# A change to a kernel

A Trainium2 kernel in raw Bass. Each change is traced through the code before it is run; then its result is given, and at the end why.

## The inputs

From the reference program:

~~~python
kernel_name = 'mk_gnn_preln_d2_gnn_r8_4cfd62'
~~~

The reference program's inputs, by name, type and shape:

~~~text
x: float32 [6250, 128]
src: int32 [200000]
dst: int32 [200000]
edge_attr_64: float32 [200000, 64]
edge_weight: float32 [200000]
L0_gnn_We1: float32 [64, 128]
L0_gnn_be1: float32 [128]
L0_gnn_We2: float32 [128, 128]
L0_gnn_be2: float32 [128]
L0_gnn_Wt: float32 [1, 128]
L0_gnn_bt: float32 [128]
L0_gnn_Wn1: float32 [256, 128]
L0_gnn_bn1: float32 [128]
L0_gnn_Wn2: float32 [128, 128]
L0_gnn_bn2: float32 [128]
L1_gnn_W1: float32 [128, 128]
L1_gnn_b1: float32 [128]
L1_gnn_W2: float32 [128, 128]
L1_gnn_b2: float32 [128]
~~~

## The kernel

This version passes the check below. Parts that the changes do not touch are left out, as marked.

~~~python
from contextlib import ExitStack
import concourse.bass as bass
from concourse import mybir
F32 = mybir.dt.float32
F32R = mybir.dt.float32r
BF16 = mybir.dt.bfloat16
F16 = mybir.dt.float16
I32 = mybir.dt.int32
ALU = mybir.AluOpType
ACT = mybir.ActivationFunctionType
AX = mybir.AxisListType
P = 128
D = 128
K_EDGE = 64
N_NODES = 6250
N_EDGES = 200000
EPS = 1e-5
NT = -(-N_NODES // P)
GT = 7
NG = NT // GT
N_PAD = NT * P
assert NG * GT == NT
TB = 4
BLK = TB * P
RING = 4
NPAIR = -(-N_EDGES // (2 * BLK * RING)) * RING
NBODY = NPAIR // RING
NB = 2 * NPAIR
NTILE = NB * TB
E_PAD = NTILE * P
W_LOG2 = 6
W = 1 << W_LOG2
ACC = N_PAD + W
NBP = 98
NBJ = NB // NBP
assert NBP * NBJ == NB
MAX_SWEEPS = N_PAD // W + 1
FULL_TILES = N_EDGES // P
TAIL = N_EDGES % P
assert TAIL in (0, 32, 64, 96)
CW = 10
TP = NT + NT % 2
CK = CW * TP
VTS = (6, 6, 4, 4)
VT1 = 4
VH = max(VTS) // 2
VH1 = VT1 // 2
CB = 12
LC = NBODY - 1
NW0 = RING * LC
NLB = NW0 // CB
NSTEP = NLB // 2
LBODY = 2 * NSTEP - 1
NWIN = NW0 + CB * NSTEP
NWG = 3
NH = NWIN // NWG
NWE = NW0 // NH
CSUM = CW * NT
C_NODES = NWIN * CW
assert NLB * CB == NW0 and 2 * NSTEP == NLB and NWG * NH == NWIN and NWE * NH == NW0 and NWG == NWE + 1 and NH <= P and CK <= 512 and LBODY + 1 < NBODY
assert len(VTS) == RING
ROUND = 1.5 * 2.0 ** 23
VISIT = 2048
MAX_VISITS = -(-NTILE // min(min(VTS), VT1))
assert all(v % 2 == 0 for v in VTS + (VT1,)) and NTILE < VISIT and VISIT * (NTILE + 1) < 2 ** 24
SLOTS = ((), (), (0, 1, 2), (3, 4, 5), (6, 7), (), (8, 9), (10, 11))
assert sum(SLOTS, ()) == tuple(range(CB))
NP3 = 3
NSLOT = 4
def gnn_program(nc, x, ea, ew, src, src_tiles, dst_tiles, dst_blocks, We1, be1, We2, be2, Wt, bt, Wn1, bn1, Wn2, bn2,
                W1, b1, W2, b2, out):
    ctx = ExitStack()
    with ctx:
        def sb(name, shape, dt=F32):
            return ctx.enter_context(nc.sbuf_tensor(name, shape, dt))
        def sem(name):
            return ctx.enter_context(nc.semaphore(name))
        def dram(name, shape, dt=F32):
            return nc.dram_tensor(name, shape, dt, kind="Internal").ap()
# ... lines 80 to 110 left out
        iota_s = sb("iota_s", [P, W])
        EC = E_PAD // P
        CROW = CB * CW
        VP = max(max(VTS), VT1)
# ... lines 115 to 123 left out
        at = sum(sizes) + 2 * BLK
        src_i = arena[:, at:at + NTILE].bitcast(I32)
        count_stages = [arena[:, at + i * CSUM:at + (i + 1) * CSUM] for i in (0, 1)]
        KEYS = 2 * (NTILE + VP)
        nodes_flat = nodes[:, :, :].rearrange("p t d -> p (t d)")
        keys0, keys1 = nodes_flat[:, 0:KEYS], arena[:, 0:KEYS]
        (src_b0, key0), (src_b1, key1) = ([k[:, i * (NTILE + VP):(i + 1) * (NTILE + VP)] for i in range(2)]
                                          for k in (keys0, keys1))
        def one_hot_tiles(words, n):
            keys_at = n * P // 2
            return (words[:, 0:keys_at].bitcast(BF16).rearrange("p (t c) -> p t c", t=n),
                    words[:, keys_at:keys_at + n * CK // 2].bitcast(BF16).rearrange("p (t c) -> p t c", t=n))
# ... lines 136 to 138 left out
        at = KEYS
# ... lines 140 to 142 left out
        hot_src1, hot_key1 = one_hot_tiles(arena[:, at:], 2 * VH1)
# ... lines 144 to 164 left out
        RROW = RING * 2 * TB * D
# ... lines 166 to 169 left out
        rows1 = big[:, :].bitcast(BF16).rearrange("p (u q t i d) -> p u q t i d", u=RING, q=2, t=TB, i=NP3)
        PARTS = NSLOT * GT * D * NP3 // 2
        parts = big[:, 0:PARTS].bitcast(BF16).rearrange("p (s t i d) -> p s t i d", s=NSLOT, t=GT, i=NP3)
        ef = sb("ef", [P, 2, BLK])
        hot = sb("hot", [P, 2, 2, TB, W], F32R)
        hot_words = hot[:, :, :, :, :].rearrange("p m q t w -> p (m q t w)")
        efs = [ef, arena[:, sum(sizes):sum(sizes) + 2 * BLK].rearrange("p (q c) -> p q c", q=2)]
        assert RING % 2 == 0
        GE = 5
        EARLY, LATE = slice(0, GE * GT), slice(GE * GT, NT)
        lefts = [a[:, 0:GT * D].rearrange("p (t d) -> p t d", t=GT) for a in
                 (ef[:, :, :].rearrange("p q c -> p (q c)"), hot_words.bitcast(F32))]
        h_stages = [big[:, i * GT * D:(i + 1) * GT * D].rearrange("p (t d) -> p t d", t=GT) for i in (0, 1)]
        biases = [big[:, i * GT * D:(i + 1) * GT * D].rearrange("p (t d) -> p t d", t=GT) for i in range(4)]
        assert 4 * GT * D <= RROW
        half_at = RROW + 2 * TB * D - GT * D
# ... lines 186 to 193 left out
        tile_up_late = own_at[:, 2 * NTILE:3 * NTILE]
        assert 3 * NTILE <= CB * CSUM
        meets, firsts = (nodes_flat[:, i * NTILE:(i + 1) * NTILE] for i in (2, 3))
        assert 4 * NTILE <= NT * D and NTILE == EC
        hot_sum = sb("hot_sum", [P, 2, 2, W], F32R)
        cand_row, span_row = hot_words[0:1, 0:NB].bitcast(F32), hot_words[0:1, NB:2 * NB].bitcast(I32)
        hot1 = hot[:, 0, 0, :, :].rearrange("p t w -> p (t w)").bitcast(BF16).rearrange("p (q t w) -> p q t w", q=2, t=TB)
        BANK = 512
        ps = ctx.enter_context(nc.psum_tensor("ps", [P, 8 * BANK], F32))
        p_hid = [ps[:, q * BANK:(q + 1) * BANK] for q in (0, 1)]
        p_ef = [ps[:, q * BANK:(q + 1) * BANK] for q in (3, 4)]
        p_pre = [ps[:, q * BANK:(q + 1) * BANK] for q in (5, 6)]
        p_hid2, p_ef2, p_pre2 = (ps[:, q * BANK:(q + 2) * BANK] for q in (0, 3, 5))
        p_agg = ps[:, 7 * BANK:7 * BANK + 4 * W].rearrange("p (q s w) -> p q s w", q=2, s=2)
        p_iota = ps[:, 7 * BANK + 4 * W:7 * BANK + 5 * W]
        p_c = [ps[:, q * BANK:q * BANK + CK] for q in (0, 1)]
        p_c0 = ps[:, 2 * BANK:2 * BANK + CK]
        p_stored, p_own = (ps[:, q * BANK:q * BANK + CROW] for q in (2, 3))
        p_turn, p_prod = ([ps[:, q * BANK:q * BANK + GT * D].rearrange("p (t d) -> p t d", t=GT) for q in pair]
                          for pair in ((0, 4), (2, 6)))
        ident = sb("ident", [P, P])
        x_loaded = [sem(f"x_loaded{g}") for g in range(NG)]
# ... lines 216 to 267 left out
        turned1 = sem("turned1")
        acc1_made = sem("acc1_made")
        idx1_loaded = [sem(f"idx1_loaded{u}") for u in range(RING)]
        gathered1 = [[sem(f"gathered1{u}{q}") for q in (0, 1)] for u in range(RING)]
        slot1_free = sem("slot1_free")
        hot1_made = sem("hot1_made")
        acc1_added = sem("acc1_added")
        tile_ends_loaded = sem("tile_ends_loaded")
        tile_up_made = sem("tile_up_made")
        win_made = sem("win_made")
        win_stored = sem("win_stored")
        win_loaded = sem("win_loaded")
        late_win_loaded = sem("late_win_loaded")
        late_ends_loaded = sem("late_ends_loaded")
        src_loaded = sem("src_loaded")
        c_hot = sem("c_hot")
        c_hot_free = sem("c_hot_free")
        c_built = sem("c_built")
        c_moved = sem("c_moved")
        c_stored = [sem(f"c_stored{i}") for i in (0, 1)]
# ... lines 288 to 290 left out
        rows_added = sem("rows_added")
# ... lines 292 to 301 left out
        N_PARAMS = 14
        block = ctx.enter_context(nc.Block())
        def load_params(engine):
            return (engine.value_load(params[0:1, 0:1], min_val=1, max_val=MAX_SWEEPS),
                    engine.value_load(params[0:1, 1:2], min_val=0, max_val=NBODY - LBODY - 1),
                    engine.value_load(params[0:1, 2:3], min_val=LBODY + 1, max_val=MAX_SWEEPS * NBODY),
                    engine.value_load(params[0:1, 3:4], min_val=LBODY + 1, max_val=NBODY))
        def body_at(start, b):
            return nc.s_assert_within(start + b, 0, NBODY - 1,
                                      skip_runtime_bounds_check_because="b ends at NBODY - start")
        def early_group(b, u):
            return b + (u * LC - 1) if u else LC - b
        def load_sums(engine, at):
            engine.dma_start(stored_sums.rearrange("p i a n -> p i (a n)"),
                             counts_d[bass.ds(at, CB), :, :].rearrange("w p c -> p w c")).then_inc(sums_loaded, 16)
        def group(ap, g):
            return ap[:, bass.ds(g * GT, GT)]
        def acc_group(g, which=0):
            v = acc[:, which, 0:N_PAD].rearrange("f (p t) -> f t p", t=NT)
            return v[:, bass.ds(g * GT, GT), :]
        @block.sync
        def _(sp):
# ... lines 324 to 327 left out
            sp.dma_start(wn1a[:, :], Wn1[0:D, :]).then_inc(wn1a_loaded, 16)
            sp.dma_start(bn1_r[:, :], bn1.rearrange("(a d) -> a d", a=1).to_broadcast([P, D])).then_inc(bn1_loaded, 16)
            sp.dma_start(dst_b, dst_blocks).then_inc(dst_loaded, 16)
            sp.dma_start(dst_t[:, :], dst_tiles).then_inc(dst_tiles_loaded, 16)
            for to, of in ((wn1b, Wn1[D:2 * D, :]), (we2, We2), (wn2, Wn2), (w1, W1), (w2, W2)):
                sp.dma_start(to[:, :], of).then_inc(params_loaded, 16)
            for q in (0, 1):
                sp.dma_start(we1[q * K_EDGE:(q + 1) * K_EDGE, :], We1).then_inc(params_loaded, 16)
# ... lines 336 to 338 left out
            for to, b in ((bn2_r, bn2), (b2_r, b2)):
                sp.dma_start(to[:, :], b.rearrange("(a d) -> a d", a=1).to_broadcast([P, D])).then_inc(params_loaded, 16)
            sp.dma_start(src_i, src_tiles).then_inc(src_loaded, 16)
            ew_v = ew.rearrange("p c -> (p c)").rearrange("(n c) -> n c", c=2 * BLK)
# ... lines 343 to 368 left out
            great_one = great_d.rearrange("(a n) -> a n", a=1)
            sp.dma_start(great_all[:, :], great_one.to_broadcast([P, NB])).then_inc(base_loaded, 16)
            sp.dma_start(base_all[:, :], one_row.to_broadcast([P, NB])).then_inc(base_loaded, 16)
            t0 = table0.rearrange("(p t) d -> p t d", t=NT)
            with sp.Fori(0, NG) as g:
# ... lines 374 to 392 left out
            for i in (0, 1):
                sp.wait_ge(c_stored[i], 16 + 16 * (NW0 // 2))
            load_sums(sp, 0)
            for u in range(RING):
# ... lines 397 to 403 left out
            for g in range(NG):
                sp.wait_ge(parts_made, g + 1)
                sp.dma_start(t1[:, g * GT:(g + 1) * GT, :], parts[:, g % NSLOT].rearrange("p t i d -> p t (i d)"))\
                  .then_inc(table1_stored[g % NSLOT], 16)
            def load_indices(b, u, done):
                for q in (0, 1):
                    sp.wait_ge(gathered1[u][q], done * (16 * TB))
                pair = body_at(start, b) * RING + u
                sp.dma_start(idx[:, u, :], src[bass.ds(pair, 1), :, :].rearrange("a p t -> p (a t)"))\
                  .then_inc(idx1_loaded[u], 16)
# ... lines 414 to 435 left out
        def _(pool):
# ... lines 437 to 456 left out
            def gather_block(table, to, u, q, landed):
                for t in range(TB):
                    at = q * TB + t
                    pool.indirect_dma_start(
                        to(u, q, t), None, table,
                        bass.IndirectOffsetOnAxis(ap=idx[:, u, at:at + 1], axis=0))\
                        .then_inc(landed[u][q], 16)
            def gather_pair(table, to, u, landed):
                for q in (0, 1):
                    gather_block(table, to, u, q, landed)
            def to_rows(u, q, t):
                return rows[:, u, q, t, :]
            def to_rows1(u, q, t):
                return rows1[:, u, q, t].rearrange("p i d -> p (i d)")
# ... lines 471 to 474 left out
            def gather_body(b, free=False):
                for u in range(RING):
                    pool.wait_ge(pre_made, b * (2 * RING) + (2 * u + 2 - 2 * RING))
                    pool.wait_ge(idx_loaded[u], b * 16 + 16)
                    if not free:
                        pool.wait_ge(ef_mm, b * (2 * RING) + 2 * u)
                    pool.sem_inc(pairs_begun, 1)
                    gather_block(table0, to_rows, u, 0, gathered)
                    if not free:
                        pool.wait_ge(agg_mm, b * RING + (u - 2))
                    pool.sem_inc(pairs_begun, 1)
                    gather_block(table0, to_rows, u, 1, gathered)
# ... lines 487 to 508 left out
            with pool.Fori(0, total) as b:
                for u in range(RING):
                    pool.wait_ge(slot1_free, b * RING + u + 1)
                    pool.wait_ge(idx1_loaded[u], b * 16 + 16)
                    pool.sem_inc(pairs_begun, 1)
                    gather_pair(table1, to_rows1, u, gathered1)
        @block.scalar
        def _(act):
            def root(which, tiles):
                act.wait_ge(var_made, which)
                act.activation(var[:, tiles], var[:, tiles], ACT.Sqrt).then_inc(root_made, 1)
# ... lines 520 to 529 left out
            def hidden(n, first):
                act.wait_ge(hid_mm, n + 2)
                if not first:
                    act.wait_ge(ef_mm, n)
                act.activation(hid[:, :, :].rearrange("p q c -> p (q c)"), p_hid2, ACT.Relu, bias=be1_c).then_inc(hid_made, 2)
            def weight(b, u):
                act.wait_ge(ew_loaded[u], b * 16 + 16)
                v = tw[:, u, :, :].rearrange("p q c -> p (q c)")
                act.activation(v, v, ACT.Sigmoid, bias=bt_c, scale=wt_c).then_inc(tw_made, 2)
            def message(n, m):
                act.wait_ge(pre_made, n + 2)
                v = msg[:, m, :, :, :].rearrange("p q t d -> p (q t d)")
                act.activation(v, v, ACT.Relu).then_inc(msg_made, 2)
            def pair_step(b, u, since):
                n = b * (2 * RING) + 2 * u
                hidden(n, since == 0)
                weight(b, u)
                if since >= 2:
                    message(n - 4, u % 2)
            def pass_entries(begin, end, loaded):
                act.wait_ge(win_made, end)
                for h in range(begin, end):
                    act.dma_start(win_d[h * NH:(h + 1) * NH].rearrange("(p a) -> p a", a=1), win_i[0:NH, h:h + 1])\
                       .then_inc(win_stored, 16)
                act.wait_ge(win_stored, 16 * end)
                act.dma_start(win_row[:, begin * NH:end * NH], win_d[begin * NH:end * NH].rearrange("(a n) -> a n", a=1))\
                   .then_inc(loaded, 16)
            def store_counts(b, u):
                n = b * RING + (u - RING)
                act.wait_ge(c_built, n + 1)
                act.wait_ge(c_stored[u % 2], b * 32 + (u // 2 * 16 - 16))
                act.activation(count_stages[u % 2].rearrange("p (a n) -> p n a", n=CW),
                               p_c0.rearrange("p (n a) -> p n a", a=TP)[:, :, 0:NT], ACT.Copy).then_inc(c_moved, 1)
                act.wait_ge(c_moved, n + 2)
                act.dma_start(counts_d[bass.ds(early_group(b, u), 1), :, :].rearrange("a p c -> p (a c)"), count_stages[u % 2])\
                   .then_inc(c_stored[u % 2], 16)
# ... lines 566 to 591 left out
            for g in range(NG):
                if g >= 2:
                    act.wait_ge(upd_mm, g - 1)
                act.activation(stages[g % 2], acc_group(g), ACT.Copy).then_inc(acc_staged, 1)
            root(2, EARLY)
            act.wait_ge(stats_made, 2)
# ... lines 598 to 611 left out
                    act.wait_ge(upd_mm, NG)
                if g >= NSLOT:
                    act.wait_ge(table1_stored[g % NSLOT], 16 * (g // NSLOT))
                act.wait_ge(normed1, g + 1)
                act.activation(parts[:, g % NSLOT, :, 0, :], nodes[:, g * GT:(g + 1) * GT, :], ACT.Copy)\
                   .then_inc(parts_first, 1)
            pass_entries(NWE, NWG, late_win_loaded)
            def move_counts(k, which):
                for i in which:
                    act.wait_ge(c_built, k * CB + (NW0 + i + 1))
                    act.activation(own_sums[:, i, :, :].rearrange("p a n -> p n a"),
                                   p_c[i % 2].rearrange("p (n a) -> p n a", a=TP)[:, :, 0:NT], ACT.Copy).then_inc(c_moved, 1)
            def step(k, last):
                act.wait_ge(rows_done, k * 3 + 1)
                load_sums(act, k * (2 * CB) + CB)
                move_counts(k, sum(SLOTS[:5], ()))
                if not last:
                    act.wait_ge(rows_done, k * 3 + 2)
                    load_sums(act, k * (2 * CB) + 2 * CB)
                move_counts(k, sum(SLOTS[5:], ()))
# ... lines 632 to 638 left out
            step(NSTEP - 1, True)
            act.wait_ge(acc1_added, total * (2 * RING))
            act.wait_ge(rows_added, 3 * NSTEP + 1)
            for g in (0, 1):
                act.activation(h_stages[g], acc_group(g), ACT.Copy).then_inc(h_staged, 1)
            for g in range(NG):
                act.wait_ge(hid2_mm, g + 1)
                if g >= 2:
                    act.wait_ge(out_mm, g - 1)
                act.activation(stages[g % 2], p_turn[g % 2], ACT.Relu, bias=b1_c).then_inc(hid2_made, 1)
                if g + 2 < NG:
                    act.activation(h_stages[g % 2], acc_group(g + 2), ACT.Copy).then_inc(h_staged, 1)
        @block.tensor
        def _(pe):
# ... lines 653 to 673 left out
            def hidden_products(b, u, n, first):
                pe.wait_ge(ea_loaded[u], b * 16 + 16)
                if not first:
                    pe.wait_ge(hid_made, n)
                for q in (0, 1):
                    k = slice(q * K_EDGE, (q + 1) * K_EDGE)
                    pe.matmul(p_hid[q], we1[k, :], ea_s[k, u, :], start=True, stop=True).then_inc(hid_mm, 1)
            def edge_products(n, first):
                for q in (0, 1):
                    if q == 0:
                        pe.wait_ge(hid_made, n + 2)
                    if not first and q == 0:
                        pe.wait_ge(ef_made, n)
                    pe.matmul(p_ef[q], we2[:, :], hid[:, q, :], start=True, stop=True).then_inc(ef_mm, 1)
            def message_products(n, m, first):
                for q in (0, 1):
                    if q == 0:
                        pe.wait_ge(ef_made, n + 2)
                        if not first:
                            pe.wait_ge(pre_made, n)
                    for t in range(TB):
                        i = pe.matmul(p_pre[q][:, t * D:(t + 1) * D], efs[m][:, q, t * P:(t + 1) * P], wn1b[:, :],
                                      start=True, stop=True)
                    i.then_inc(pre_mm, 1)
            def aggregate(n, m, first):
                pe.wait_ge(msg_made, n + 2)
                pe.wait_ge(hot_made, n + 2)
                if not first:
                    pe.wait_ge(acc_added, n)
                for q in (0, 1):
                    for t in range(TB):
                        pe.matmul(p_agg[:, q, 0, :], msg[:, m, q, t, :], hot_f[:, m, q, t, :],
                                  start=(t == 0), stop=(t == TB - 1))
                pe.wait_ge(hot_summed, n + 2)
                i = pe.matmul(p_agg[0:1, :, 1, :], ones[:, :], hot_sum[:, m, :, :], start=True, stop=True)
                i.then_inc(agg_mm, 1)
            seen = pe.alloc_register("seen")
            pe.reg_mov(seen, 0)
            def count_edges(win, moved, to, hots, keys, tiles, half):
                entry = pe.value_load(win_row[0:1, bass.ds(win, 1)], min_val=0, max_val=VISIT * (NTILE + 1) - 1)
                visits = nc.s_assert_within((entry // VISIT + (tiles - 1)) // tiles, 1, MAX_VISITS,
# ... lines 715 to 727 left out
            def count_early(b, u):
                count_edges(early_group(b, u), b * RING + (u - RING + 1), p_c0, hot_src0, hot_key0, VTS[u], VH)
            def pair_step(b, u, since, window=None):
                n = b * (2 * RING) + 2 * u
                hidden_products(b, u, n, since == 0)
                if since >= 2:
                    message_products(n - 4, u % 2, since == 2)
                if since >= 3:
                    aggregate(n - 6, (u + 1) % 2, since == 3)
                if window:
                    count_early(*window)
                edge_products(n, since == 0)
# ... lines 740 to 762 left out
            with pe.If(sweeps > 1):
                with pe.Fori(1, sweeps) as s:
                    sweep(s, False)
            pe.wait_ge(c_moved, NW0 + 1)
            for g in range(NG):
                pe.wait_ge(acc_staged, g + 1)
                if g >= 2:
                    pe.wait_ge(x1_made, g - 1)
                for u in range(GT):
                    i = pe.matmul(p_prod[g % 2][:, u, :], stages[g % 2][:, u, :], wn2[:, :], start=True, stop=True)
                i.then_inc(upd_mm, 1)
            pe.sem_inc(slot1_free, RING)
            for g in range(NG):
                pe.wait_ge(normed1, g + 1)
                if g >= 2:
                    pe.wait_ge(acc1_made, g - 1)
                for u in range(GT):
                    i = pe.transpose(p_turn[g % 2][:, u, :], nodes[:, g * GT + u, :], ident[:, :])
                i.then_inc(turned1, 1)
            pe.wait_ge(acc1_made, NG)
            def sum_rows(b, u):
                n = b * (2 * RING) + 2 * u
                pe.wait_ge(hot1_made, n + 2)
                for q in (0, 1):
                    pe.wait_ge(gathered1[u][q], b * (16 * TB) + 16 * TB)
                    for t in range(TB):
                        for p in range(NP3):
                            i = pe.matmul(p_agg[:, q, 0, :], rows1[:, u, q, t, p, :], hot1[:, q, t, :],
                                          start=(t == 0 and p == 0), stop=(t == TB - 1 and p == NP3 - 1))
                i.then_inc(slot1_free, 1)
            def count_late(k, i):
                count_edges(k * CB + (NW0 + i), k * CB + (NW0 + i), p_c[i % 2], hot_src1, hot_key1, VT1, VH1)
            def row_sums(to, sums):
                for a in range(NT):
                    m = pe.matmul(to, nodes[:, a, :], sums[:, :, a, :], start=(a == 0), stop=(a == NT - 1))
                m.then_inc(rows_done, 1)
            def stored_rows(l, added):
                pe.wait_ge(sums_loaded, l * 16 + 16)
                pe.wait_ge(rows_added, added)
                row_sums(p_stored, stored_sums)
            def own_rows(k, added):
                pe.wait_ge(c_moved, k * CB + (NW0 + CB + 1))
                pe.wait_ge(rows_added, added)
                row_sums(p_own, own_sums)
            pe.wait_ge(normed1, NG)
            stored_rows(0, 1)
            for u in range(RING):
                sum_rows(0, u)
                if u == 1:
                    pe.wait_ge(late_win_loaded, 16)
                if u:
                    for i in range(4 * u - 4, 4 * u):
# ... lines 815 to 829 left out
            with pe.Fori(LBODY, total) as b:
                for u in range(RING):
                    sum_rows(b, u)
            pe.wait_ge(acc1_added, total * (2 * RING))
            pe.wait_ge(rows_added, 3 * NSTEP + 1)
            for g in range(NG + 1):
                if g < NG:
# ... lines 837 to 852 left out
        def _(dve):
            step = [0]
            def chain(instruction):
                step[0] += 1
                return instruction.then_inc(dve_chain, 1)
            def settle():
                dve.wait_ge(dve_chain, step[0])
            chain(dve.memset(stats[:, :, :], 0.0))
            def variances(tiles):
# ... lines 862 to 874 left out
                settle()
                dve.tensor_scalar(var_t, var_t, EPS, None, ALU.add).then_inc(var_made, 1)
            def scales(which, tiles):
                dve.wait_ge(root_made, which)
                chain(dve.reciprocal(rstd[:, tiles], var[:, tiles]))
                settle()
                dve.scalar_tensor_tensor(out=shift[:, tiles], in0=mean[:, tiles], scalar=-1.0, in1=rstd[:, tiles],
                                         op0=ALU.mult, op1=ALU.mult).then_inc(stats_made, 1)
# ... lines 883 to 901 left out
            for g in range(NG + 1):
                if g < NG:
                    dve.wait_ge(turned, g + 1)
                    if g >= 2:
                        dve.wait_ge(prod_made, g - 1)
                    dve.tensor_copy(stages2[g % 2], p_turn[g % 2]).then_inc(stage2_made, 1)
                m = g - 1
                if m >= 0:
# ... lines 910 to 915 left out
            def first_windows():
                chain(dve.tensor_copy(base_now[:, :], base_all[0:1, :]))
                chain(dve.tensor_tensor(rel[:, :].rearrange("p (n t) -> p n t", t=TB),
                                        dst_t[:, :].rearrange("p (n t) -> p n t", t=TB),
                                        base_all[:, :].rearrange("p (n a) -> p n a", a=1).to_broadcast([P, NB, TB]),
                                        ALU.subtract))
                settle()
                chain(dve.memset(rel[:, FULL_TILES + (TAIL > 0):NTILE], -float(2 * N_PAD)))
                if TAIL:
                    chain(dve.memset(rel[TAIL:P, FULL_TILES:FULL_TILES + 1], -float(2 * N_PAD)))
                settle()
            def next_windows(done, n):
                dve.tensor_scalar(rel[:, :], rel[:, :], float(W), None, ALU.subtract).then_inc(done, 1)
                dve.tensor_scalar(base_now[:, :], base_now[:, :], W, N_PAD, ALU.add, ALU.min).then_inc(done, 1)
                dve.wait_ge(done, n * 2 + 2)
                dve.sem_inc(windows_moved, 1)
            iota_t, iota1_t = (p_iota.rearrange("p (a w) -> p a w", a=1).to_broadcast([P, n, W]) for n in (2 * TB, TB))
            def one_hot(to, iota, b, u, q):
                at = b * (RING * 2 * TB) + (2 * u + q) * TB
                r = rel[:, bass.ds(at, TB)].rearrange("p (t a) -> p t a", a=1).to_broadcast([P, TB, W])
                return dve.tensor_tensor(to[:, q, :, :], iota, r, ALU.is_equal)
            dve.wait_ge(base_loaded, 32)
            dve.wait_ge(consts_made, 10)
# ... lines 939 to 964 left out
            def window_base(blk):
                return dve.value_load(base_now[0:1, bass.ds(blk, 1)], min_val=0, max_val=N_PAD)
            def add_sums(total, blk, pairs):
                starts = [window_base(blk + q) for q in (0, 1)]
                dve.wait_ge(agg_mm, pairs)
                for q, at in enumerate(starts):
                    to = acc[:, :, bass.ds(at, W)]
                    dve.wait_ge(acc_added, total + q)
                    dve.tensor_tensor(to, p_agg[:, q, :, :], to, ALU.add).then_inc(acc_added, 1)
            def messages(n, s, b, u):
                dve.wait_ge(pre_mm, n + 2)
                for q in (0, 1):
                    dve.wait_ge(gathered[u][q], (s * NBODY + b) * (16 * TB) + 16 * TB)
                dve.tensor_tensor(msg[:, u % 2, :, :, :].rearrange("p q t d -> p (q t d)"), p_pre2,
                                  rows[:, u, :, :, :].rearrange("p q t d -> p (q t d)"), ALU.add).then_inc(pre_made, 2)
            def pair_hots0(b, u):
                at = b * (RING * 2 * TB) + 2 * u * TB
                r = rel[:, bass.ds(at, 2 * TB)].rearrange("p (t a) -> p t a", a=1).to_broadcast([P, 2 * TB, W])
                dve.tensor_tensor(hot[:, u % 2, :, :, :].rearrange("p q t w -> p (q t) w"), iota_t, r, ALU.is_equal)\
                   .then_inc(hot_made, 2)
            def sum_hots(n, m):
                dve.wait_ge(hot_made, n + 2)
                with nc.allow_low_precision("sums of four zeros and ones"):
                    dve.tensor_reduce(hot_sum[:, m, :, :], hot[:, m, :, :, :].rearrange("p q t w -> p q w t"), AX.X, ALU.add)\
                       .then_inc(hot_summed, 2)
            def weigh(n, u):
                dve.wait_ge(ef_mm, n + 2)
                dve.wait_ge(tw_made, n + 2)
                dve.scalar_tensor_tensor(out=efs[u % 2][:, :, :].rearrange("p q c -> p (q c)"), in0=p_ef2, scalar=be2_c,
                                         in1=tw[:, u, :, :].rearrange("p q c -> p (q c)"), op0=ALU.add, op1=ALU.mult)\
                   .then_inc(ef_made, 2)
            seen = dve.alloc_register("seen")
            dve.reg_mov(seen, 0)
            iota_v = iota_b[:, :].rearrange("p (a c) -> p a c", a=1)
            def window_entry(win, tiles):
                entry = dve.value_load(win_row[0:1, bass.ds(win, 1)], min_val=0, max_val=VISIT * (NTILE + 1) - 1)
                first = entry % VISIT
                visits = nc.s_assert_within((entry // VISIT + (tiles - 1)) // tiles, 1, MAX_VISITS,
                                            skip_runtime_bounds_check_because="the entry's form")
                return win, first, visits
            def window_hots(entry, hots, keys, src_b, key, tiles, half):
                win, first, visits = entry
                with dve.Fori(0, visits) as v:
                    at = nc.s_assert_within(first + v * tiles, 0, NTILE - 1,
                                            skip_runtime_bounds_check_because="the last visit begins at a tile")
                    made = dve.snap(seen, min_val=0, max_val=NWIN * MAX_VISITS * 2)
                    n = tiles // 2
                    for h in (0, 1):
                        dve.wait_ge(c_hot_free, made + (h + 1))
                        half_src = src_b[:, h * n:NTILE + VP][:, bass.ds(at, n)].rearrange("p (t a) -> p t a", a=1)
                        dve.tensor_tensor(hots[:, h * half:h * half + n, :], iota_v.to_broadcast([P, n, P]),
                                          half_src.to_broadcast([P, n, P]), ALU.is_equal)
                        for t in range(n):
                            m = dve.tensor_scalar(keys[:, h * half + t, :], iota_k[:, :], win_off[:, bass.ds(win, 1)],
                                                  key[:, h * n + t:NTILE + VP][:, bass.ds(at, 1)],
                                                  ALU.add, ALU.is_equal)
                        m.then_inc(c_hot, 1)
                    dve.reg_add(seen, seen, 2)
# ... lines 1023 to 1055 left out
            def window_entries(h, tleast_all=tleast_all, tgreat_all=tgreat_all, tile_up=tile_up, meets=meets, firsts=firsts):
                w = slice(0, NH)
                low, high, first, last, n = (win_n[w, i:i + 1] for i in range(5))
                chain(dve.tensor_scalar(low, win_low[w, :], float(h * NH * CW), None, ALU.add))
                chain(dve.tensor_scalar(high, win_low[w, :], float(h * NH * CW + CW - 1), None, ALU.add))
                settle()
                chain(dve.tensor_scalar(meets[w, :], tleast_all[w, :], high, None, ALU.is_le))
                settle()
                chain(dve.scalar_tensor_tensor(out=meets[w, :], in0=tgreat_all[w, :], scalar=low, in1=meets[w, :],
                                               op0=ALU.is_ge, op1=ALU.mult))
                settle()
                chain(dve.scalar_tensor_tensor(out=firsts[w, :], in0=tile_up[w, :], scalar=-float(NTILE + 1), in1=meets[w, :],
                                               op0=ALU.add, op1=ALU.mult))
                settle()
                chain(dve.tensor_reduce(first, firsts[w, :], AX.X, ALU.min))
                chain(dve.tensor_tensor(meets[w, :], meets[w, :], tile_up[w, :], ALU.mult))
                settle()
                chain(dve.tensor_reduce(last, meets[w, :], AX.X, ALU.max))
                chain(dve.tensor_scalar(first, first, float(NTILE), None, ALU.add))
                settle()
                chain(dve.tensor_scalar(first, first, float(NTILE - 1), None, ALU.min))
                settle()
                chain(dve.tensor_tensor(n, last, first, ALU.subtract))
                settle()
                chain(dve.tensor_scalar(n, n, 1.0, float(VISIT), ALU.max, ALU.mult))
                settle()
                dve.tensor_tensor(win_i[w, h:h + 1], n, first, ALU.add).then_inc(win_made, 1)
# ... lines 1083 to 1116 left out
            def add_bias(g):
                x_g = xs[:, g * GT:(g + 1) * GT, :]
                dve.wait_ge(bias_made, g + 1)
                dve.tensor_tensor(x_g, x_g, biases[g % len(biases)], ALU.add).then_inc(x1_chain, 1)
            def update(g):
                x_g = xs[:, g * GT:(g + 1) * GT, :]
                dve.wait_ge(upd_mm, g + 1)
                dve.wait_ge(x1_chain, g + 1)
                dve.tensor_tensor(x_g, x_g, p_prod[g % 2], ALU.add).then_inc(x1_made, 1)
            def statistics(g):
                dve.wait_ge(x1_made, g + 1)
                for t in range(g * GT, (g + 1) * GT):
                    i = dve.bn_stats(stats[:, t, :], xs[:, t, :])
                i.then_inc(x1_stats, 1)
            def remainder(g):
                dve.wait_ge(parts_first, g + 1)
                if g >= 2:
                    dve.wait_ge(parts_made, g - 1)
                dve.tensor_tensor(lefts[g % 2], nodes[:, g * GT:(g + 1) * GT, :], parts[:, g % NSLOT, :, 0, :],
                                  ALU.subtract).then_inc(left_made, 1)
            def third_part(g):
                dve.wait_ge(parts_second, g + 1)
                dve.tensor_tensor(parts[:, g % NSLOT, :, 2, :], lefts[g % 2], parts[:, g % NSLOT, :, 1, :],
                                  ALU.subtract).then_inc(parts_made, 1)
# ... lines 1141 to 1156 left out
            dve.wait_ge(x1_stats, NG)
            variances(LATE)
            third_part(0)
            remainder(1)
            scales(3, LATE)
            for g in range(2, NG):
                remainder(g)
                third_part(g - 1)
            third_part(NG - 1)
            first_windows()
            for g in range(NG):
                dve.wait_ge(turned1, g + 1)
                dve.tensor_copy(acc_group(g), p_turn[g % 2]).then_inc(acc1_made, 1)
            dve.wait_ge(acc1_made, NG)
            dve.wait_ge(late_ends_loaded, 32)
            dve.wait_ge(tile_up_made, 2)
            window_entries(NWE, tleast_late, tgreat_late, tile_up_late, tleast_late.bitcast(F32), tgreat_late.bitcast(F32))
            settle()
            chain(dve.tensor_scalar(dense_edges, dst_t[:, :], float(C_NODES), -float(2 * N_PAD), ALU.is_lt, ALU.mult))
            settle()
            chain(dve.tensor_tensor(rel[:, :], rel[:, :], dense_edges, ALU.add))
            chain(dve.tensor_copy(p_iota, iota_s[:, :]))
            settle()
            def add_sums1(starts, added, total, pairs):
                dve.wait_ge(rows_added, added)
                dve.wait_ge(slot1_free, pairs + RING)
                for q, at in enumerate(starts):
                    to = acc[:, 0, bass.ds(at, W)]
                    dve.wait_ge(acc1_added, total + q)
                    dve.tensor_tensor(to, p_agg[:, q, 0, :], to, ALU.add).then_inc(acc1_added, 1)
            def pair_hots(b, u):
                for q in (0, 1):
                    one_hot(hot1, iota1_t, b, u, q).then_inc(hot1_made, 1)
            def pair_bases(b, u):
                return [window_base(b * (2 * RING) + 2 * u + q) for q in (0, 1)]
            def pair_sums(starts, n, u, added):
                add_sums1(starts, added, n * (2 * RING) + 2 * u, n * RING + u + 1)
            dve.wait_ge(keys_moved, 1)
            for i in (0, 1):
                dve.wait_ge(c_stored[i], 16 + 16 * (NW0 // 2))
            dve.sem_inc(rows_added, 1)
            def add_rows(p_rows, done, at, blocks):
                dve.wait_ge(rows_done, done + 1)
                dve.wait_ge(acc1_added, blocks)
                to = acc[:, 0, bass.ds(at, CROW)]
                dve.tensor_tensor(to, p_rows, to, ALU.add).then_inc(rows_added, 1)
            def add_stored(l, done, blocks):
                add_rows(p_stored, done, l * CROW, blocks)
            def add_own(k, done, blocks):
                add_rows(p_own, done, k * CROW + NLB * CROW, blocks)
            def slot(k, b, u, windows, added):
                at = body_at(start, b)
                pair_hots(at, u)
                starts = pair_bases(at, u)
                for i in windows:
                    window_hots(window_entry(k * CB + (NW0 + i), VT1), hot_src1, hot_key1, src_b1, key1, VT1, VH1)
                pair_sums(starts, b, u, added)
            for u in range(RING):
                if u == 1:
                    dve.wait_ge(late_win_loaded, 16)
                slot(0, 0, u, range(4 * u - 4, 4 * u) if u else (), 1 if u < 2 else 2)
                if u == 1:
                    add_stored(0, 0, 4)
            with dve.Fori(1, NSTEP) as k:
                for t in range(2 * RING):
                    b = k * 2 + (t // RING - 1)
                    slot(k, b, t % RING, SLOTS[t], k * 3 + (-1, 0, 1, 1, 2, 2, 2, 2)[t])
                    blocks = b * (2 * RING) + (2 * (t % RING) + 2)
                    if t == 0:
                        add_stored(k * 2 - 1, k * 3 - 2, blocks)
                    if t == 1:
                        add_own(k - 1, k * 3 - 1, blocks)
                    if t == 3:
                        add_stored(k * 2, k * 3, blocks)
            add_stored(NLB - 1, 3 * NSTEP - 2, LBODY * 2 * RING)
            dve.wait_ge(rows_added, 3 * NSTEP)
            add_own(NSTEP - 1, 3 * NSTEP - 1, LBODY * 2 * RING)
            with dve.Fori(LBODY, bodies) as b:
                for u in range(RING):
                    pair_hots(body_at(start, b), u)
                    pair_sums(pair_bases(body_at(start, b), u), b, u, 3 * NSTEP + 1)
            with dve.If(sweeps > 1):
                body = dve.alloc_register("body")
                dve.reg_mov(body, bodies)
                with dve.Fori(1, sweeps) as s:
                    done = dve.snap(body, min_val=0, max_val=MAX_SWEEPS * NBODY)
                    dve.wait_ge(acc1_added, done * (2 * RING))
                    next_windows(rel1_made, s - 1)
                    with dve.Fori(0, bodies) as b:
                        done = dve.snap(body, min_val=0, max_val=MAX_SWEEPS * NBODY)
                        for u in range(RING):
                            pair_hots(body_at(start, b), u)
                            pair_sums(pair_bases(body_at(start, b), u), done, u, 3 * NSTEP + 1)
                        dve.reg_add(body, body, 1)
            b2_g = b2_r[:, :].rearrange("p (a d) -> p a d", a=1).to_broadcast([P, GT, D])
            for g in range(NG):
                x_g, y = xs[:, g * GT:(g + 1) * GT, :], stages2[g % 2]
                dve.wait_ge(out_mm, g + 1)
                dve.tensor_tensor(y, p_prod[g % 2], b2_g, ALU.add).then_inc(out_chain, 1)
# ... lines 1256 to 1258 left out
def kernel(x, src, dst, edge_attr_64, edge_weight, **w):
# ... lines 1260 to 1283 left out
    args = {k: nc.dram_tensor(f"in_{k}", a.shape, mybir.dt.from_np(a.dtype), kind="ExternalInput").ap()
            for k, a in arrays.items()}
    out = nc.dram_tensor("out", (P, NT * D), F32, kind="ExternalOutput").ap()
# ... lines 1287 to 1290 left out
~~~

## The check

Each version is built for the chip and then run in the instruction-level simulator with its race detector on. The run must end, and the outputs must be finite and agree with the reference within bounds. A version can fail by a data race, a semaphore race, a deadlock, NaN or inf, wrong values, a read of memory that it has not written, or a refusal by the build. The simulator fills memory that was never written with NaN and refuses most reads of bytes that still belong to an earlier tile. The race detector takes semaphore waits and drains, with what follows from them, as order. Queue order serves between TensorE's matmuls and transposes, except in the row-tile case below; on another engine it does not order a compute instruction's write after an earlier compute instruction's read, whatever the distance. It also counts as data races, when nothing orders them, two engines on one PSUM bank and 32-partition quadrant, reads included; two matmuls from different row tiles of one tiling mode into one bank and quadrant; and two Pool instructions in which different Q7 cores both read or both write the same 16 partitions, the cores being counted from each operand's start partition. A wait on an engine's compute instruction covers its earlier compute instructions. Most reads of SBUF or PSUM bytes last written under another tensor's name are refused, padding included.

## Change 1, to the kernel above

~~~diff
--- before.py
+++ after.py
@@ -176,6 +176,7 @@
         efs = [ef, arena[:, sum(sizes):sum(sizes) + 2 * BLK].rearrange("p (q c) -> p q c", q=2)]
         assert RING % 2 == 0
         GE = 5
+        GD = 4
         EARLY, LATE = slice(0, GE * GT), slice(GE * GT, NT)
         lefts = [a[:, 0:GT * D].rearrange("p (t d) -> p t d", t=GT) for a in
                  (ef[:, :, :].rearrange("p q c -> p (q c)"), hot_words.bitcast(F32))]
@@ -197,7 +198,8 @@
         assert 4 * NTILE <= NT * D and NTILE == EC
         hot_sum = sb("hot_sum", [P, 2, 2, W], F32R)
         cand_row, span_row = hot_words[0:1, 0:NB].bitcast(F32), hot_words[0:1, NB:2 * NB].bitcast(I32)
-        hot1 = hot[:, 0, 0, :, :].rearrange("p t w -> p (t w)").bitcast(BF16).rearrange("p (q t w) -> p q t w", q=2, t=TB)
+        hot1 = [hot[:, 0, s, :, :].rearrange("p t w -> p (t w)").bitcast(BF16).rearrange("p (q t w) -> p q t w", q=2, t=TB)
+                for s in (0, 1)]
         BANK = 512
         ps = ctx.enter_context(nc.psum_tensor("ps", [P, 8 * BANK], F32))
         p_hid = [ps[:, q * BANK:(q + 1) * BANK] for q in (0, 1)]
@@ -206,6 +208,8 @@
         p_hid2, p_ef2, p_pre2 = (ps[:, q * BANK:(q + 2) * BANK] for q in (0, 3, 5))
         p_agg = ps[:, 7 * BANK:7 * BANK + 4 * W].rearrange("p (q s w) -> p q s w", q=2, s=2)
         p_iota = ps[:, 7 * BANK + 4 * W:7 * BANK + 5 * W]
+        p_agg1 = [ps[:, q * BANK:q * BANK + 2 * W].rearrange("p (q w) -> p q w", q=2) for q in (7, 6)]
+        p_iota1 = ps[:, 5 * BANK:5 * BANK + W]
         p_c = [ps[:, q * BANK:q * BANK + CK] for q in (0, 1)]
         p_c0 = ps[:, 2 * BANK:2 * BANK + CK]
         p_stored, p_own = (ps[:, q * BANK:q * BANK + CROW] for q in (2, 3))
@@ -278,6 +282,7 @@
         win_stored = sem("win_stored")
         win_loaded = sem("win_loaded")
         late_win_loaded = sem("late_win_loaded")
+        acc1_late = sem("acc1_late")
         late_ends_loaded = sem("late_ends_loaded")
         src_loaded = sem("src_loaded")
         c_hot = sem("c_hot")
@@ -615,6 +620,9 @@
                 act.wait_ge(normed1, g + 1)
                 act.activation(parts[:, g % NSLOT, :, 0, :], nodes[:, g * GT:(g + 1) * GT, :], ACT.Copy)\
                    .then_inc(parts_first, 1)
+            for g in range(GD, NG):
+                act.wait_ge(turned1, g + 1)
+                act.activation(acc_group(g), p_turn[g % 2], ACT.Copy).then_inc(acc1_late, 1)
             pass_entries(NWE, NWG, late_win_loaded)
             def move_counts(k, which):
                 for i in which:
@@ -774,12 +782,15 @@
             pe.sem_inc(slot1_free, RING)
             for g in range(NG):
                 pe.wait_ge(normed1, g + 1)
-                if g >= 2:
+                if 2 <= g < GD + 2:
                     pe.wait_ge(acc1_made, g - 1)
+                if g >= GD + 2:
+                    pe.wait_ge(acc1_late, g - 1 - GD)
                 for u in range(GT):
                     i = pe.transpose(p_turn[g % 2][:, u, :], nodes[:, g * GT + u, :], ident[:, :])
                 i.then_inc(turned1, 1)
-            pe.wait_ge(acc1_made, NG)
+            pe.wait_ge(acc1_made, GD)
+            pe.wait_ge(acc1_late, NG - GD)
             def sum_rows(b, u):
                 n = b * (2 * RING) + 2 * u
                 pe.wait_ge(hot1_made, n + 2)
@@ -787,7 +798,7 @@
                     pe.wait_ge(gathered1[u][q], b * (16 * TB) + 16 * TB)
                     for t in range(TB):
                         for p in range(NP3):
-                            i = pe.matmul(p_agg[:, q, 0, :], rows1[:, u, q, t, p, :], hot1[:, q, t, :],
+                            i = pe.matmul(p_agg1[u % 2][:, q, :], rows1[:, u, q, t, p, :], hot1[u % 2][:, q, t, :],
                                           start=(t == 0 and p == 0), stop=(t == TB - 1 and p == NP3 - 1))
                 i.then_inc(slot1_free, 1)
             def count_late(k, i):
@@ -798,14 +809,15 @@
                 m.then_inc(rows_done, 1)
             def stored_rows(l, added):
                 pe.wait_ge(sums_loaded, l * 16 + 16)
-                pe.wait_ge(rows_added, added)
+                if added is not None:
+                    pe.wait_ge(rows_added, added)
                 row_sums(p_stored, stored_sums)
             def own_rows(k, added):
                 pe.wait_ge(c_moved, k * CB + (NW0 + CB + 1))
                 pe.wait_ge(rows_added, added)
                 row_sums(p_own, own_sums)
             pe.wait_ge(normed1, NG)
-            stored_rows(0, 1)
+            stored_rows(0, None)
             for u in range(RING):
                 sum_rows(0, u)
                 if u == 1:
@@ -929,7 +941,7 @@
                 dve.tensor_scalar(base_now[:, :], base_now[:, :], W, N_PAD, ALU.add, ALU.min).then_inc(done, 1)
                 dve.wait_ge(done, n * 2 + 2)
                 dve.sem_inc(windows_moved, 1)
-            iota_t, iota1_t = (p_iota.rearrange("p (a w) -> p a w", a=1).to_broadcast([P, n, W]) for n in (2 * TB, TB))
+            iota_t, iota1_t = (i.rearrange("p (a w) -> p a w", a=1).to_broadcast([P, n, W]) for i, n in ((p_iota, 2 * TB), (p_iota1, TB)))
             def one_hot(to, iota, b, u, q):
                 at = b * (RING * 2 * TB) + (2 * u + q) * TB
                 r = rel[:, bass.ds(at, TB)].rearrange("p (t a) -> p t a", a=1).to_broadcast([P, TB, W])
@@ -1160,14 +1172,15 @@
             remainder(1)
             scales(3, LATE)
             for g in range(2, NG):
+                if g >= 3:
+                    dve.wait_ge(turned1, g - 2)
+                    dve.tensor_copy(acc_group(g - 3), p_turn[(g - 3) % 2]).then_inc(acc1_made, 1)
                 remainder(g)
                 third_part(g - 1)
             third_part(NG - 1)
             first_windows()
-            for g in range(NG):
-                dve.wait_ge(turned1, g + 1)
-                dve.tensor_copy(acc_group(g), p_turn[g % 2]).then_inc(acc1_made, 1)
-            dve.wait_ge(acc1_made, NG)
+            dve.wait_ge(acc1_made, GD)
+            dve.wait_ge(acc1_late, NG - GD)
             dve.wait_ge(late_ends_loaded, 32)
             dve.wait_ge(tile_up_made, 2)
             window_entries(NWE, tleast_late, tgreat_late, tile_up_late, tleast_late.bitcast(F32), tgreat_late.bitcast(F32))
@@ -1175,22 +1188,21 @@
             chain(dve.tensor_scalar(dense_edges, dst_t[:, :], float(C_NODES), -float(2 * N_PAD), ALU.is_lt, ALU.mult))
             settle()
             chain(dve.tensor_tensor(rel[:, :], rel[:, :], dense_edges, ALU.add))
-            chain(dve.tensor_copy(p_iota, iota_s[:, :]))
+            chain(dve.tensor_copy(p_iota1, iota_s[:, :]))
             settle()
-            def add_sums1(starts, added, total, pairs):
+            def add_sums1(b, u, added, n):
+                starts = pair_bases(b, u)
                 dve.wait_ge(rows_added, added)
-                dve.wait_ge(slot1_free, pairs + RING)
+                dve.wait_ge(slot1_free, n * RING + (u + 1 + RING))
                 for q, at in enumerate(starts):
                     to = acc[:, 0, bass.ds(at, W)]
-                    dve.wait_ge(acc1_added, total + q)
-                    dve.tensor_tensor(to, p_agg[:, q, 0, :], to, ALU.add).then_inc(acc1_added, 1)
+                    dve.wait_ge(acc1_added, n * (2 * RING) + (2 * u + q))
+                    dve.tensor_tensor(to, p_agg1[u % 2][:, q, :], to, ALU.add).then_inc(acc1_added, 1)
             def pair_hots(b, u):
                 for q in (0, 1):
-                    one_hot(hot1, iota1_t, b, u, q).then_inc(hot1_made, 1)
+                    one_hot(hot1[u % 2], iota1_t, b, u, q).then_inc(hot1_made, 1)
             def pair_bases(b, u):
                 return [window_base(b * (2 * RING) + 2 * u + q) for q in (0, 1)]
-            def pair_sums(starts, n, u, added):
-                add_sums1(starts, added, n * (2 * RING) + 2 * u, n * RING + u + 1)
             dve.wait_ge(keys_moved, 1)
             for i in (0, 1):
                 dve.wait_ge(c_stored[i], 16 + 16 * (NW0 // 2))
@@ -1204,37 +1216,50 @@
                 add_rows(p_stored, done, l * CROW, blocks)
             def add_own(k, done, blocks):
                 add_rows(p_own, done, k * CROW + NLB * CROW, blocks)
-            def slot(k, b, u, windows, added):
-                at = body_at(start, b)
-                pair_hots(at, u)
-                starts = pair_bases(at, u)
+            def slot(k, b, u, windows, added, last, following):
+                entries = [window_entry(k * CB + (NW0 + i), VT1) for i in windows[:1]]
+                if last is not None:
+                    add_sums1(body_at(start, last[0]), last[1], added, last[0])
+                if following is not None:
+                    pair_hots(body_at(start, following[0]), following[1])
                 for i in windows:
-                    window_hots(window_entry(k * CB + (NW0 + i), VT1), hot_src1, hot_key1, src_b1, key1, VT1, VH1)
-                pair_sums(starts, b, u, added)
+                    entry = entries[0] if i == windows[0] else window_entry(k * CB + (NW0 + i), VT1)
+                    window_hots(entry, hot_src1, hot_key1, src_b1, key1, VT1, VH1)
+            pair_hots(body_at(start, 0), 0)
             for u in range(RING):
                 if u == 1:
                     dve.wait_ge(late_win_loaded, 16)
-                slot(0, 0, u, range(4 * u - 4, 4 * u) if u else (), 1 if u < 2 else 2)
+                slot(0, 0, u, tuple(range(4 * u - 4, 4 * u)) if u else (), 1 if u < 2 else 2,
+                     (0, u - 1) if u else None, (0, u + 1) if u < RING - 1 else (1, 0))
                 if u == 1:
-                    add_stored(0, 0, 4)
+                    add_stored(0, 0, 2)
             with dve.Fori(1, NSTEP) as k:
                 for t in range(2 * RING):
                     b = k * 2 + (t // RING - 1)
-                    slot(k, b, t % RING, SLOTS[t], k * 3 + (-1, 0, 1, 1, 2, 2, 2, 2)[t])
-                    blocks = b * (2 * RING) + (2 * (t % RING) + 2)
+                    before, after = (k * 2 + ((t + i) // RING - 1) for i in (-1, 1))
+                    slot(k, b, t % RING, SLOTS[t], k * 3 + (-1, 0, 1, 1, 2, 2, 2, 2)[t],
+                         (before, (t - 1) % RING), (after, (t + 1) % RING))
+                    blocks = b * (2 * RING) + 2 * (t % RING)
                     if t == 0:
                         add_stored(k * 2 - 1, k * 3 - 2, blocks)
                     if t == 1:
                         add_own(k - 1, k * 3 - 1, blocks)
                     if t == 3:
                         add_stored(k * 2, k * 3, blocks)
+            add_sums1(body_at(start, LBODY - 1), RING - 1, 3 * NSTEP - 1, LBODY - 1)
+            pair_hots(body_at(start, LBODY), 1)
             add_stored(NLB - 1, 3 * NSTEP - 2, LBODY * 2 * RING)
             dve.wait_ge(rows_added, 3 * NSTEP)
             add_own(NSTEP - 1, 3 * NSTEP - 1, LBODY * 2 * RING)
-            with dve.Fori(LBODY, bodies) as b:
-                for u in range(RING):
-                    pair_hots(body_at(start, b), u)
-                    pair_sums(pair_bases(body_at(start, b), u), b, u, 3 * NSTEP + 1)
+            for u in range(RING):
+                add_sums1(body_at(start, LBODY), u, 3 * NSTEP + 1, LBODY)
+                if u + 2 < RING:
+                    pair_hots(body_at(start, LBODY), u + 2)
+            with dve.If(bodies > LBODY + 1):
+                with dve.Fori(LBODY + 1, bodies) as b:
+                    for u in range(RING):
+                        pair_hots(body_at(start, b), u)
+                        add_sums1(body_at(start, b), u, 3 * NSTEP + 1, b)
             with dve.If(sweeps > 1):
                 body = dve.alloc_register("body")
                 dve.reg_mov(body, bodies)
@@ -1246,7 +1271,7 @@
                         done = dve.snap(body, min_val=0, max_val=MAX_SWEEPS * NBODY)
                         for u in range(RING):
                             pair_hots(body_at(start, b), u)
-                            pair_sums(pair_bases(body_at(start, b), u), done, u, 3 * NSTEP + 1)
+                            add_sums1(body_at(start, b), u, 3 * NSTEP + 1, done)
                         dve.reg_add(body, body, 1)
             b2_g = b2_r[:, :].rearrange("p (a d) -> p a d", a=1).to_broadcast([P, GT, D])
             for g in range(NG):
~~~

### Trace

1. Hunks in order.
- `GD = 4`: splits the seven groups (NT = 49, GT = 7, NG = 7).
- `hot1` becomes two bf16 views: `hot_words` 0..255 and 256..511.
- `p_agg1` lies in banks 7 and 6, `p_iota1` in bank 5. New semaphore `acc1_late`.
- ScalarE copies `p_turn` groups 4..6 into `acc`; VectorE copies groups 0..3 inside the remainder loop.
- TensorE's transpose waits change; `sum_rows` uses the two slots; `stored_rows(0, None)` loses its `rows_added` wait.
- The VectorE second pass is pipelined: slot p adds pair p-1 and makes the one-hots of p+1. Block counts, epilogue and an `If` change with it.

2. Constants: NBODY = 49, LC = 48, NW0 = 192, NLB = 16, NSTEP = 8, LBODY = 15.

3. Transposes over `p_turn`, banks 0 and 4. Groups 2..5 wait `acc1_made` >= g-1: group 5 waits for 4, so VectorE's copy of group 3, the earlier user of bank 4, is complete. Group 6 waits `acc1_late` >= 6-1-4 = 1, which is ScalarE's copy of group 4, the earlier user of bank 0. VectorE at g = 3..6 waits `turned1` >= 1..4 and copies 0..3, four increments, equal to GD. ScalarE waits 5, 6, 7. While VectorE reads group 3 in bank 4, ScalarE may read group 4 in bank 0: different banks. After the loop, `acc1_made` 4 and `acc1_late` 3 protect bank 0 from the later `p_c[0]` products.

4. Does that order cycle? At g = 3 VectorE needs `turned1` 1, so TensorE must have left the update products. Their `x1_made` increments precede, because VectorE has passed `dve.wait_ge(x1_stats, NG)`. ScalarE's parts for group 6 need `table1_stored[2]` >= 16, hence `parts_made` 3, from `third_part(2)` at g = 3, whose waits do not involve groups 4..6 of the transposes. ScalarE starts its new copies only after all of `parts_first`. VectorE's g = 6 turn needs `turned1` 4, and TensorE's group 3 asks `acc1_made` 2 beside `normed1` 4. No cycle shows.

5. Are the `acc` writes ordered against earlier readers? TensorE waits `acc_staged` for every group before any transpose, so `turned1` implies ScalarE's staging reads are done. VectorE's group 3 copy and ScalarE's group 4 copy can overlap in time, in one address span. `acc_group` takes element p*49+t, with t in 21..27 against 28..34: the bytes are disjoint. VectorE's first read-modify-write of `acc` comes after `dve.wait_ge(acc1_late, NG - GD)`. ScalarE reading PSUM and writing fp32 SBUF is legal.

6. `stored_rows(0, None)` writes bank 2. Earlier users: `p_c0`, read by ScalarE, covered by `c_moved` >= NW0 + 1; and `p_prod[0]`, read by VectorE's `update(6)`. `acc1_made` 4 comes from a VectorE instruction after `x1_stats` NG, so it covers every update. Its operands are covered by `normed1` NG and `sums_loaded` 16. The removed wait held nothing else that these lines show. The next stored group keeps its count: `rows_added` is still 1 from the `sem_inc`, then 2 after `add_stored(0, ...)`.

7. Is bank 5 clean for `p_iota1`? VectorE writes it after its pass-0 reads of `p_pre2`, with several settles between. TensorE's second-pass targets are banks 0, 1, 2, 3, 6, 7; ScalarE reads 0 and 1. The following `settle()` orders the write before the first `pair_hots`. In the output stage `p_turn` and `p_prod` use 0, 4, 2, 6. `p_agg1[1]` in bank 6 replaces `p_prod[1]`, whose last update read is covered as in step 6.

8. The one-hot slots. `hot1[1]` lies inside `lefts[1]`. Its last reads are in `third_part`, a VectorE instruction, and in the maker of `parts_second`, which `third_part` waits for. A VectorE write after a VectorE read of the same bytes needs a wait or an explicit drain: the settles in `first_windows()` and `window_entries` wait on later VectorE instructions, so they cover those reads.

9. Pipeline by hand. Before slot 0: hots(0,0), `hot1_made` 2. Slot 0: hots(0,1), 4. Slot 1: add(0,0) waits `slot1_free` 0+(0+1+4) = 5, that is RING plus one pair; then hots(0,2) into slot 0, which TensorE has finished reading. TensorE's pair 2 waits `hot1_made` 6, raised after add(0,0) in VectorE's stream, so bank 7 has been read before it is rewritten. Meanwhile pair 1 goes to bank 6: no conflict. add(0,0) waits `acc1_added` 0 and 1, leaving 2; `add_stored(0, 0, 2)` asks 2 and raises `rows_added` to 2.
Slot 2: add(0,1) asks `rows_added` 2. Slot 3 makes hots(1,0).

10. Middle trip, k = 1: t = 0 has b = 1, before = 2+(-1//4-1) = 0, after = 1. It adds (0,3), giving `acc1_added` 8; `blocks` = 8. It needs `rows_added` 2 and leaves 3. t = 1 needs 3, `blocks` 10, leaves 4. t = 2 and 3 need 4; the add at t = 3 precedes `add_stored`, leaving 5; t = 4..7 need 5. k = 2 needs 3*2-1 = 5. Each read-modify-write of `acc` therefore waits for the previous kind.

11. Last trip, k = 7: t = 7 has before 14 and after 15 = LBODY, so it makes hots(15,0). Next comes add(14,3), needing 3*8-1 = 23, which k = 7 leaves; `acc1_added` becomes 120. hots(15,1) then reuses a slot freed by add(14,3). `add_stored` and `add_own` ask 120 and take `rows_added` to 24 and 25. Body 15 adds u = 0..3 with hots u+2 after each of the first two, asking 25. Every pair of body 15 gets its hots once. `start` is at most 33, so 33+15 = 48 stays inside `body_at`.

12. Remaining bodies. `bodies` has minimum 16, and the `If` skips an empty loop. There each pair makes hots and adds at once; alternating slots stay safe since the previous pair is finished. Later sweeps pass `done` as the body count, and no one-hots are prefetched across `next_windows`, before which VectorE waits `acc1_added` for everything earlier.

13. Could delaying each sum stall the others? Hots reach TensorE one slot earlier, window hots keep their slots, and row additions still follow their slot's windows. Pool needs `slot1_free`, raised by TensorE, not the sums. The middle of TensorE's loop (815 to 829) is left out; in VectorE's stream only sums moved later, and only final waits ask for `acc1_added` on other engines. `window_entry` is read ahead only after `late_win_loaded`. One semaphore is added; the total cannot be formed.

14. Weighing: no fault was found. The riskiest access is TensorE refilling `p_agg1[u % 2]` two pairs later; `pe.wait_ge(hot1_made, n + 2)`, raised after the sum of the earlier pair, closes it. The shared span of `acc` written by ScalarE and VectorE is closed by disjoint elements. Left-out TensorE lines and register use remain as doubt. The forecast is a pass.

Verdict before the run: it passes the check (chance of passing: 82 in 100).

### Result

The version passed the check.

## Why change 1 passed

A near version failed with a data race:

~~~text
PsumBankConflict: PSUM bank conflict (core 0): PE WRITE(ps) and the earlier DVE READ(ps) both use PSUM bank 7, partitions 0-31, and nothing orders them: the earlier instruction is DVE instruction #3203 and engine PE is only synchronized with DVE instructions through #3201.
Prior Instruction I-52181 : DVE TensorTensor out=[dt.bfloat16@hot_set+768:[[2048, 128], [1, 256]]] in=[dt.float32@ps_set+3840:[[4096, 128], [0, 4], [1, 64]], dt.float32@rel_set:R[DVE_tmp_52186][[1568, 128], [1, 4], [0, 64]]] op=AluOpType.is_equal  update:S[hot1_made]++1
[cut]
~~~

From that version to this one:

~~~diff
--- before.py
+++ after.py
@@ -209,4 +209,6 @@
         p_agg = ps[:, 7 * BANK:7 * BANK + 4 * W].rearrange("p (q s w) -> p q s w", q=2, s=2)
         p_iota = ps[:, 7 * BANK + 4 * W:7 * BANK + 5 * W]
+        p_agg1 = [ps[:, q * BANK:q * BANK + 2 * W].rearrange("p (q w) -> p q w", q=2) for q in (7, 6)]
+        p_iota1 = ps[:, 5 * BANK:5 * BANK + W]
         p_c = [ps[:, q * BANK:q * BANK + CK] for q in (0, 1)]
         p_c0 = ps[:, 2 * BANK:2 * BANK + CK]
@@ -797,5 +799,5 @@
                     for t in range(TB):
                         for p in range(NP3):
-                            i = pe.matmul(p_agg[:, q, u % 2, :], rows1[:, u, q, t, p, :], hot1[u % 2][:, q, t, :],
+                            i = pe.matmul(p_agg1[u % 2][:, q, :], rows1[:, u, q, t, p, :], hot1[u % 2][:, q, t, :],
                                           start=(t == 0 and p == 0), stop=(t == TB - 1 and p == NP3 - 1))
                 i.then_inc(slot1_free, 1)
@@ -940,5 +942,5 @@
                 dve.wait_ge(done, n * 2 + 2)
                 dve.sem_inc(windows_moved, 1)
-            iota_t, iota1_t = (p_iota.rearrange("p (a w) -> p a w", a=1).to_broadcast([P, n, W]) for n in (2 * TB, TB))
+            iota_t, iota1_t = (i.rearrange("p (a w) -> p a w", a=1).to_broadcast([P, n, W]) for i, n in ((p_iota, 2 * TB), (p_iota1, TB)))
             def one_hot(to, iota, b, u, q):
                 at = b * (RING * 2 * TB) + (2 * u + q) * TB
@@ -1187,5 +1189,5 @@
             settle()
             chain(dve.tensor_tensor(rel[:, :], rel[:, :], dense_edges, ALU.add))
-            chain(dve.tensor_copy(p_iota, iota_s[:, :]))
+            chain(dve.tensor_copy(p_iota1, iota_s[:, :]))
             settle()
             def add_sums1(b, u, added, n):
@@ -1196,5 +1198,5 @@
                     to = acc[:, 0, bass.ds(at, W)]
                     dve.wait_ge(acc1_added, n * (2 * RING) + (2 * u + q))
-                    dve.tensor_tensor(to, p_agg[:, q, u % 2, :], to, ALU.add).then_inc(acc1_added, 1)
+                    dve.tensor_tensor(to, p_agg1[u % 2][:, q, :], to, ALU.add).then_inc(acc1_added, 1)
             def pair_hots(b, u):
                 for q in (0, 1):
~~~

The easiest break is running one-hots ahead of the matmuls. Slot p makes the one-hots of pair p+1 while TensorE may still sum pair p, and each one-hot reads the iota from PSUM. `p_iota1 = ps[:, 5 * BANK:5 * BANK + W]` keeps that read out of banks 7 and 6, where `p_agg1` lies.

The near version left iota in bank 7. The message's input `ps_set+3840` is 7*512 + 4*64, the old `p_iota`. Its output `hot_set+768` is slot 1, q = 1 (512 + 256). TensorE was synchronized through #3201, the read is #3203, and the write is likely the preceding pair's matmul. The old kernel was safe because each pair's sum preceded the next pair's one-hots.

The near version also kept both partial sums in bank 7, so its sum of one pair could have met the next pair's matmuls (not run). Now they alternate banks, and TensorE refills a bank two pairs later behind `pe.wait_ge(hot1_made, n + 2)`, raised after VectorE's sum.

The deciding rule is the check's and the message's: two engines on one bank and quadrant need an order. The Trainium skill's PSUM page says such overlap raises an error on the chip.

The trace in hindsight. The forecast was right. Steps 7, 9 and 14 decided it: iota outside the matmul banks, and a refill ordered by `hot1_made`.

False: step 3, "banks 0 and 4", and step 7, "use 0, 4, 2, 6". A group holds 7*128 = 896 fp32, more than a 512-element bank, so `p_turn` occupies banks 0-1 and 4-5, `p_prod` 2-3 and 6-7. Bank 5 is therefore shared with `p_turn[1]`. The waits on `acc1_made` GD and `acc1_late` NG - GD precede the iota write, and TensorE's wait on `acc1_added` precedes the output stage, which next uses `p_turn`, so the conclusion stands.

Step 8 (the maker of `parts_second`) and step 13 (TensorE's middle loop, semaphore total) rested on left-out lines; the pass settles them for this run.

To carry over. When a change lets one engine prepare the next step while TensorE still accumulates, list the PSUM banks of every operand, constants included, with each view's full width in banks. Any bank and quadrant shared with TensorE's target needs a wait.
